# A change to a kernel

A Trainium2 kernel in Tile for eight cores. Each change is traced through the code before it is run; then its result is given, and at the end why.

## The inputs

From the reference program:

~~~python
kernel_name = 'mk_adj_ffn_d1_adj_r2_20ecc3'
~~~

The reference program's inputs, by name, type and shape, before any split over the cores:

~~~text
x: bfloat16 [128, 128, 128]
adj: bfloat16 [128, 128, 128]
L0_gnn_e_weight: bfloat16 [128, 128]
L0_gnn_Wx: bfloat16 [128, 128]
L0_gnn_Wh: bfloat16 [128, 128]
L0_gnn_b: bfloat16 [128]
L0_ffn_gate_w: bfloat16 [128, 16]
L0_ffn_gate_b: bfloat16 [16]
L0_ffn_w1: bfloat16 [16, 128, 256]
L0_ffn_b1: bfloat16 [16, 256]
L0_ffn_w2: bfloat16 [16, 256, 128]
L0_ffn_b2: bfloat16 [16, 128]
L0_ffn_gamma: bfloat16 [128]
L0_ffn_beta: bfloat16 [128]
~~~

## The kernel

This version passes the check below.

~~~python
import contextlib
from concourse import mybir, masks
import concourse.bass as bass
BF = mybir.dt.bfloat16
F32 = mybir.dt.float32
ALU = mybir.AluOpType
ACTF = mybir.ActivationFunctionType
ENG = mybir.EngineType
NB = 16
L = 128
D = 128
NE = 16
S = 8
NCH = L // S
SP_ = 32
NA = 10
NXP = 5
NSEM = 16
def input_shard_spec():
    cores = ("core_a", "core_b", "hbm")
    return {"x": (cores, None, None), "adj": (cores, None, None)}
def kernel(tc, ins, outs):
    nc = tc.nc
    x, adj = ins["x"], ins["adj"]
    out = outs[0]
    st = contextlib.ExitStack()
    with st:
        st.enter_context(tc.manual_schedule())
        cst = st.enter_context(tc.tile_pool(name="cst", bufs=1))
        wk = st.enter_context(tc.tile_pool(name="wk", bufs=3))
        big = st.enter_context(tc.tile_pool(name="big", bufs=3))
        hp = st.enter_context(tc.tile_pool(name="hp", bufs=5))
        dr = st.enter_context(tc.tile_pool(name="dr", bufs=3, space=bass.MemoryType.DRAM))
        ppx = st.enter_context(tc.tile_pool(name="ppx", bufs=2, space=bass.MemoryType.PSUM))
        ppz = st.enter_context(tc.tile_pool(name="ppz", bufs=3, space=bass.MemoryType.PSUM))
        ppo = st.enter_context(tc.tile_pool(name="ppo", bufs=2, space=bass.MemoryType.PSUM))
        ppt = st.enter_context(tc.tile_pool(name="ppt", bufs=1, space=bass.MemoryType.PSUM))
        x_l = cst.tile([128, NB, D], BF, name="x_l")
        g_l = cst.tile([128, NB, L], BF, name="g_l")
        ew = cst.tile([128, 128], BF, name="ew")
        wx = cst.tile([128, 128], BF, name="wx")
        wh = cst.tile([128, 128], BF, name="wh")
        bvec = cst.tile([128, 1], BF, name="bvec")
        gw = cst.tile([128, NE], BF, name="gw")
        b2 = cst.tile([128, D], BF, name="b2")
        gam = cst.tile([128, D], BF, name="gam")
        bet = cst.tile([128, D], BF, name="bet")
        gbt = cst.tile([128, NE], BF, name="gbt")
        w1 = cst.tile([128, NE, 256], BF, name="w1")
        w1a = cst.tile([128, NE, 256], BF, name="w1a")
        x_t = cst.tile([128, NCH, D], BF, name="x_t")
        w2 = cst.tile([128, NE, 2, D], BF, name="w2")
        def ld_x(c):
            def f():
                nc.sync.dma_start(out=x_t[:, c, :], in_=x[:, c * S:(c + 1) * S, :].rearrange("b t d -> b (t d)"))
            return f
        for q in range(4):
            bs = slice(q * 4, q * 4 + 4)
            nc.sync.dma_start(out=x_l[:, bs, :], in_=x[bs].rearrange("b l d -> l b d"))
            nc.sync.dma_start(out=g_l[:, bs, :], in_=adj[bs].rearrange("b l d -> l b d"))
        nc.scalar.dma_start(out=ew[:], in_=ins["L0_gnn_e_weight"][:, :])
        nc.scalar.dma_start(out=wx[:], in_=ins["L0_gnn_Wx"][:, :])
        warm = cst.tile([128, 1], F32, name="warm")
        nc.vector.memset(warm[:], 0.0)
        nc.scalar.activation(warm[:], warm[:], ACTF.Tanh)
        nc.sync.dma_start(out=bvec[:], in_=ins["L0_gnn_b"][:].rearrange("(p o) -> p o", o=1))
        nc.sync.dma_start(out=wh[:], in_=ins["L0_gnn_Wh"][:, :])
        nc.sync.dma_start(out=gw[:], in_=ins["L0_ffn_gate_w"][:, :])
        for c in range(8):
            ld_x(c)()
        nc.sync.dma_start(out=w1[:], in_=ins["L0_ffn_w1"].rearrange("e h f -> h e f"))
        nc.sync.dma_start(out=w1a[127:128, :, :], in_=ins["L0_ffn_b1"].rearrange("(o e) f -> o e f", o=1))
        nc.sync.dma_start(out=gbt[:], in_=ins["L0_ffn_gate_b"][:].partition_broadcast(128))
        nc.sync.dma_start(out=bet[:], in_=ins["L0_ffn_beta"][:].partition_broadcast(128))
        for c in range(8, NCH):
            ld_x(c)()
        nc.sync.dma_start(out=w2[:], in_=ins["L0_ffn_w2"].rearrange("e (a p) h -> p e a h", p=128))
        nc.vector.memset(b2[:], 0.0)
        nc.sync.dma_start(out=b2[0:NE, :], in_=ins["L0_ffn_b2"][:, :])
        nc.sync.dma_start(out=gam[:], in_=ins["L0_ffn_gamma"][:].partition_broadcast(128))
        idf = cst.tile([128, 128], F32, name="idf")
        masks.make_identity(nc, idf[:])
        half = cst.tile([128, 4], F32, name="half")
        nc.gpsimd.memset(half[:], 0.5)
        nhalf = cst.tile([128, 1], F32, name="nhalf")
        nc.gpsimd.memset(nhalf[:], -0.5)
        h0 = cst.tile([128, NB], BF, name="h0")
        nc.vector.memset(h0[:], 0.0)
        ones = cst.tile([128, 512], BF, name="ones")
        nc.vector.memset(ones[:], 1.0)
        Gp = [cst.tile([128, 128], BF, name=f"Gp{i}") for i in range(2)]
        xa = [cst.tile([128, 128], BF, name=f"xa{i}") for i in range(2)]
        for i in range(2):
            nc.vector.memset(Gp[i][:], 0.0)
            nc.vector.memset(xa[i][:], 1.0)
        cmat = cst.tile([128, 128], BF, name="cmat")
        nc.vector.tensor_scalar(cmat[:], idf[:], 1.0 / 128, None, ALU.subtract)
        idb = cst.tile([128, 128], BF, name="idb")
        nc.vector.tensor_copy(idb[:], idf[:])
        amat = cst.tile([128, 128], BF, name="amat")
        nc.gpsimd.affine_select(out=amat[:], in_=idb[:], compare_op=ALU.is_ge, fill=-1.0, base=126,
                                pattern=[[0, 128]], channel_multiplier=-1)
        rmat = cst.tile([128, 128], BF, name="rmat")
        nc.vector.tensor_copy(rmat[:], idb[:])
        nc.vector.memset(rmat[:, 127:128], -1.0)
        nc.gpsimd.affine_select(out=rmat[:], in_=rmat[:], compare_op=ALU.is_ge, fill=0.0, base=126,
                                pattern=[[0, 128]], channel_multiplier=-1)
        bdiag = cst.tile([128, 128], BF, name="bdiag")
        igh = cst.tile([128, 128 + NE], BF, name="igh")
        nc.vector.tensor_copy(igh[:, 0:128], idf[:])
        gl = cst.tile([128, NE], BF, name="gl")
        W = cst.tile([128, 128], BF, name="W")
        xT = cst.tile([128, NCH, 128], BF, name="xT")
        P_sb = cst.tile([128, L, NB], BF, name="P_sb")
        def rsq(o, v):
            nc.gpsimd.tensor_scalar(o, v, 1e-5, None, ALU.add)
            nc.gpsimd.tensor_tensor(o, o, nhalf[:], ALU.pow)
        pst = {}
        def fuse_w():
            p_e = ppt.tile([128, 128], F32, name="pt", tag="pt")
            nc.tensor.matmul(p_e[:], lhsT=ew[:], rhs=cmat[:], start=True, stop=True)
            ewT = cst.tile([128, 128], BF, name="ewT")
            nc.scalar.copy(ewT[:], p_e[:])
            p_w = ppt.tile([128, 128], F32, name="pt", tag="pt")
            nc.tensor.matmul(p_w[:], lhsT=ewT[:], rhs=wx[:], start=True, stop=True)
            nc.scalar.copy(W[:], p_w[:])
        def prep_stats(q):
            mv = wk.tile([128, 4, 2], F32, name="mv", bufs=4)
            sums = wk.tile([128, 4], F32, name="sums", bufs=4)
            rs = wk.tile([128, 4], F32, name="rs", bufs=4)
            pst[q] = mv, sums, rs
            stt = wk.tile([128, 4, 6], F32, name="stt", bufs=4)
            for j in range(4):
                nc.vector.bn_stats(stt[:, j, :], x_l[:, q * 4 + j, :])
            for j in range(4):
                nc.vector.bn_aggr(mv[:, j, :], stt[:, j, :])
            nc.gpsimd.tensor_scalar(rs[:], mv[:, :, 1], 1e-5, None, ALU.add)
            nc.gpsimd.tensor_tensor(rs[:], rs[:], half[:], ALU.pow)
            for j in range(4):
                junk = wk.tile([128, L], BF, name="junk")
                nc.scalar.activation(junk[:], g_l[:, q * 4 + j, :], ACTF.Copy, accum_out=sums[:, j:j + 1])
        def prep_agg(q):
            bs = slice(q * 4, q * 4 + 4)
            mv, sums, rs = pst[q]
            ri = wk.tile([128, 4], F32, name="ri", bufs=4)
            nc.vector.scalar_tensor_tensor(ri[:], sums[:], 1e-7, rs[:], ALU.max, ALU.mult)
            rr = wk.tile([128, 4], F32, name="rr", bufs=4)
            nc.vector.reciprocal(rr[:], ri[:])
            pz = ppz.tile([128, 4, 128], F32, name="pz", tag="pz")
            xs = wk.tile([128, 4, D], BF, name="xs", bufs=4)
            nc.vector.tensor_tensor(xs[:], x_l[:, bs, :], rr[:].unsqueeze(2).to_broadcast([128, 4, D]), ALU.mult)
            for j in range(4):
                nc.tensor.matmul(pz[:, j, :], lhsT=xs[:, j, :], rhs=g_l[:, q * 4 + j, :], start=True, stop=True)
            if q < 3:
                nc.scalar.copy(P_sb[:, :, bs], pz[:].rearrange("p b m -> p m b"))
            else:
                nc.scalar.copy(P_sb[:, 0:SP_, bs], pz[:, :, 0:SP_].rearrange("p b m -> p m b"))
                nc.vector.tensor_copy(P_sb[:, SP_:, bs], pz[:, :, SP_:].rearrange("p b m -> p m b"))
        yT = {}
        psx = {}
        def scan_bias(k):
            def f():
                p = ppx.tile([128, SP_, NB], F32, name="px", tag="px")
                psx[k] = p
                nc.tensor.matmul(p[:], lhsT=bdiag[:], rhs=ones[:], start=True, stop=False, skip_group_check=True)
            return f
        def scan_pre(k, lo=0, hi=SP_):
            def f():
                nc.tensor.matmul(psx[k][:, lo:hi, :], lhsT=W[:], rhs=P_sb[:, k * SP_ + lo:k * SP_ + hi, :],
                                 start=False, stop=False, skip_group_check=True)
            return f
        prep_stats(0)
        prep_stats(1)
        fuse_w()
        prep_agg(0)
        prep_stats(2)
        prep_agg(1)
        prep_stats(3)
        nc.vector.tensor_scalar(bdiag[:], idf[:], bvec[:, 0:1], None, ALU.mult)
        scan_bias(0)()
        prep_agg(2)
        prep_agg(3)
        units = []
        def add(key, fn):
            units.append((key, len(units), fn))
        def aug_gate():
            p = ppt.tile([128, NE], F32, name="pt", tag="pt")
            nc.tensor.matmul(p[:], lhsT=cmat[:], rhs=gw[:], start=True, stop=True)
            nc.vector.tensor_copy(igh[:, 128:], p[:])
            nc.vector.tensor_tensor(gl[:], p[:], igh[:, 128:], ALU.subtract)
        def aug_w1(e):
            def f():
                p = ppz.tile([128, 256], F32, name="pz", tag="pz")
                nc.tensor.matmul(p[:], lhsT=amat[:], rhs=w1[:, e, :], start=True, stop=True)
                nc.vector.tensor_copy(w1a[0:127, e, :], p[0:127, :])
            return f
        def tr_x(i):
            def f():
                p = ppz.tile([128, 4, 128], BF, name="pz", tag="pz")
                for j in range(4):
                    nc.tensor.transpose(p[:, j, :], x_t[:, 4 * i + j, :], idb[:])
                nc.vector.tensor_copy(xT[:, 4 * i:4 * i + 4, :], p[:])
            return f
        def scan_step(t):
            def f():
                c, tl = divmod(t, S)
                if tl == 0:
                    yT[c] = big.tile([128, NB, S], BF, name="yT", bufs=5)
                if t == 0:
                    hprev = h0[:]
                else:
                    pc, ptl = divmod(t - 1, S)
                    hprev = yT[pc][:, :, ptl]
                ps = psx[t // SP_][:, t % SP_, :]
                nc.tensor.matmul(ps, lhsT=wh[:], rhs=hprev, start=False, stop=True, skip_group_check=True)
            return f
        def scan_act(t):
            def f():
                c, tl = divmod(t, S)
                nc.scalar.activation(yT[c][:, :, tl], psx[t // SP_][:, t % SP_, :], ACTF.Tanh)
            return f
        TF = 5.0
        G8 = TF / 8
        ev = [dr.tile([8, 128, D], BF, name=f"ev{c}", bufs=1) for c in range(NCH)]
        osb = [cst.tile([128, D], BF, name=f"osb{c}") for c in range(NCH)]
        env = {c: {} for c in range(NCH)}
        cc = st.enter_context(tc.collective(replica_groups=[list(range(8))],
                                            shared_outs=[e[:] for e in ev], sems=NSEM))
        def stage_a(c, ab):
            e_ = env[c]
            def a0():
                p = ppt.tile([128, 128 + NE], F32, name="pt", tag="pt")
                yf = yT[c][:].rearrange("p b t -> p (b t)")
                pg = p[:, 128:]
                nc.tensor.matmul(p[:], lhsT=yf, rhs=igh[:], start=True, stop=False, skip_group_check=True)
                nc.tensor.matmul(pg, lhsT=yf, rhs=gl[:], start=False, stop=False, skip_group_check=True)
                nc.tensor.matmul(pg, lhsT=xT[:, c, :], rhs=igh[:, 128:], start=False, stop=False, skip_group_check=True)
                nc.tensor.matmul(pg, lhsT=xT[:, c, :], rhs=gl[:], start=False, stop=True, skip_group_check=True)
                e_["p"] = p
            def a1():
                x1 = e_["x1"] = wk.tile([128, D], F32, name="x1", bufs=3)
                nc.vector.tensor_tensor(x1[:], e_["p"][:, 0:128], x_t[:, c, :], ALU.add)
            def a1b():
                pg = e_["pg"] = wk.tile([128, NE], F32, name="pg")
                nc.scalar.copy(pg[:], e_["p"][:, 128:])
            def a2():
                stt = e_["st"] = wk.tile([128, 6], F32, name="st1")
                nc.vector.bn_stats(stt[:], e_["x1"][:])
            def a3():
                mv = e_["mv"] = wk.tile([128, 2], F32, name="mv1")
                nc.vector.bn_aggr(mv[:], e_["st"][:])
            def a4():
                r = e_["r"] = wk.tile([128, 1], F32, name="r1")
                rsq(r[:], e_["mv"][:, 1:2])
            def a4b():
                e_["x1b"] = wk.tile([128, D], F32, name="x1b", bufs=6)
                nc.gpsimd.tensor_tensor(e_["x1b"][:], e_["x1"][:], bet[:], ALU.add)
            def a5():
                lg = e_["lg"] = wk.tile([128, NE], F32, name="lg")
                nc.vector.scalar_tensor_tensor(lg[:], e_["pg"][:], e_["r"][:, 0:1], gbt[:], ALU.mult, ALU.add)
            def a6():
                mx = e_["mx"] = wk.tile([128, 8], F32, name="mx")
                nc.vector.max(mx[:], e_["lg"][:])
            def a7():
                nc.vector.tensor_scalar(xa[c % 2][:, 0:127], e_["x1"][:, 0:127], e_["mv"][:, 0:1], e_["r"][:, 0:1],
                                        ALU.subtract, ALU.mult)
            def a8():
                ctr = e_["ctr"] = wk.tile([128, 1], F32, name="ctr")
                mx = e_["mx"]
                nc.vector.tensor_scalar(ctr[:], mx[:, 0:1], mx[:, 1:2], -0.5, ALU.add, ALU.mult)
            def a9():
                msk = e_["msk"] = wk.tile([128, NE], F32, name="msk")
                nc.vector.tensor_scalar(msk[:], e_["lg"][:], e_["mx"][:, 1:2], 0.5, ALU.is_ge, ALU.mult)
            def a10():
                th = e_["th"] = wk.tile([128, NE], F32, name="th")
                nc.scalar.activation(th[:], e_["lg"][:], ACTF.Tanh, bias=e_["ctr"][:, 0:1])
            def a11():
                nc.vector.scalar_tensor_tensor(Gp[c % 2][:, 0:NE], e_["th"][:], 1.0, e_["msk"][:], ALU.add, ALU.mult)
            def a12():
                p2 = ppt.tile([128, 128], BF, name="pt", tag="pt")
                nc.tensor.transpose(p2[:], xa[c % 2][:], idb[:])
                e_["p2"] = p2
            def a13():
                e_["xaT"] = big.tile([128, 128], BF, name="xaT", bufs=5)
                nc.scalar.copy(e_["xaT"][:], e_["p2"][:])
            def a14():
                p = ppt.tile([128, 128], BF, name="pt", tag="pt")
                nc.tensor.transpose(p[:], Gp[c % 2][:], idb[:])
                e_["p3"] = p
            def a15():
                e_["GT"] = big.tile([128, 128], BF, name="GT", bufs=5)
                nc.vector.tensor_copy(e_["GT"][:], e_["p3"][:])
            def a16():
                wbc = e_["wbc"] = big.tile([128, NE, 128], BF, name="wbc", bufs=3)
                scr = dr.tile([NE, 128], BF, name="scr")
                nc.sync.dma_start(out=scr[:], in_=e_["GT"][0:NE, :])
                nc.sync.dma_start(out=wbc[:].rearrange("p e t -> p (e t)"),
                                  in_=scr[:].rearrange("e t -> (e t)").partition_broadcast(128))
            fast = ((0.05, a0), (0.4, a1), (0.38, a1b), (0.65, a2), (0.95, a3), (1.15, a4), (1.9, a4b), (2.1, a5),
                    (2.35, a6), (2.4, a7), (2.7, a8), (2.75, a9), (2.95, a10), (2.9, a12), (3.2, a13), (3.4, a11),
                    (3.6, a14), (3.8, a15), (4.1, a16))
            slots = ((3.3, a0), (4.0, a1), (3.7, a1b), (4.65, a2), (5.0, a3), (5.2, a4), (7.8, a4b), (7.15, a5),
                     (7.5, a6), (7.65, a7), (8.1, a8), (8.3, a9), (9.04, a10), (8.4, a12), (9.4, a13), (10.0, a11),
                     (10.4, a14), (10.9, a15), (11.3, a16))
            for (d, f), (ds, _) in zip(fast, slots):
                add(ab + d if c < 3 else slot(8 * (c - 3) + ds), f)
        def XS(c, i):
            def f():
                if i == 0:
                    env[c]["xs"] = big.tile([128, NA, 128], BF, name="xse", bufs=3)
                en, a, b = ((nc.gpsimd, 0, 2), (nc.gpsimd, 2, NXP), (nc.vector, NXP, NA))[i]
                en.tensor_tensor(env[c]["xs"][:, a:b, :], env[c]["wbc"][:, a:b, :],
                                 env[c]["xaT"][:].unsqueeze(1).to_broadcast([128, b - a, 128]), ALU.mult)
            return f
        ga = []
        for i in range(0, NA, 2):
            ga.append(("A", [(i, 0), (i, 1), (i + 1, 0), (i + 1, 1)]))
        d0 = NA
        gd = [("D", [(d0 + k, 0) for k in range(4)]), ("D", [(d0 + k, 1) for k in range(4)]),
              ("D", [(d0 + 4, 0), (d0 + 5, 0), (d0 + 4, 1), (d0 + 5, 1)])]
        groups = [gd[0], ga[0], gd[1], ga[1], ga[2], gd[2], ga[3], ga[4]]
        def Z(c, g, k):
            def f():
                kind, blk = groups[g]
                e_ = env[c]
                if k == 0:
                    e_["pz", g] = ppz.tile([128, 4, 128], F32, name="pz", tag="pz")
                    e_["h", g] = hp.tile([128, 4, 128], BF, name="h")
                pz, h = e_["pz", g], e_["h", g]
                lo, hi = 2 * k, 2 * k + 2
                for j in range(lo, hi):
                    e, f_ = blk[j]
                    rhs = e_["xaT"][:] if kind == "D" else e_["xs"][:, e, :]
                    nc.tensor.matmul(pz[:, j, :], lhsT=w1a[:, e, f_ * 128:(f_ + 1) * 128], rhs=rhs,
                                     start=True, stop=True)
            return f
        def RELU(c, g, k):
            def f():
                kind, blk = groups[g]
                e_ = env[c]
                pz, h = e_["pz", g], e_["h", g]
                e0 = blk[0][0]
                if kind == "A":
                    nc.scalar.activation(h[:, 2 * k:2 * k + 2, :], pz[:, 2 * k:2 * k + 2, :], ACTF.Relu)
                elif blk[0][1] != blk[3][1]:
                    nc.vector.scalar_tensor_tensor(h[:, 2 * k:2 * k + 2, :], pz[:, 2 * k:2 * k + 2, :], 0.0,
                                                   e_["wbc"][:, e0:e0 + 2, :], ALU.max, ALU.mult)
                elif k == 0:
                    nc.vector.scalar_tensor_tensor(h[:], pz[:], 0.0, e_["wbc"][:, e0:e0 + 4, :], ALU.max, ALU.mult)
            return f
        def M2(c, g, k):
            def f():
                kind, blk = groups[g]
                e_ = env[c]
                if g == 0 and k == 0:
                    e_["po"] = ppo.tile([128, D], F32, name="po")
                po = e_["po"][:]
                if g == 0 and k == 0:
                    nc.tensor.matmul(po, lhsT=e_["GT"][:], rhs=b2[:], start=True, stop=False, skip_group_check=True)
                    nc.tensor.matmul(po, lhsT=e_["xaT"][:], rhs=rmat[:], start=False, stop=False,
                                     skip_group_check=True)
                h = e_["h", g]
                for j in (2 * k, 2 * k + 1):
                    e, f_ = blk[j]
                    nc.tensor.matmul(po, lhsT=h[:, j, :], rhs=w2[:, e, f_, :],
                                     start=False, stop=(g == 7 and j == 3), skip_group_check=True)
            return f
        def stage_o(c, lb):
            e_ = env[c]
            def l0():
                y2 = e_["y2"] = wk.tile([128, D], F32, name="y2")
                nc.scalar.copy(y2[:], e_["po"][:])
            def l1():
                stt = e_["st2"] = wk.tile([128, 6], F32, name="st2")
                nc.vector.bn_stats(stt[:], e_["y2"][:])
            def l2():
                mv = e_["mv2"] = wk.tile([128, 2], F32, name="mv2")
                nc.vector.bn_aggr(mv[:], e_["st2"][:])
            def l3():
                r = e_["r2"] = wk.tile([128, 1], F32, name="r2")
                rsq(r[:], e_["mv2"][:, 1:2])
            def l4():
                o1 = e_["o1"] = wk.tile([128, D], F32, name="o1")
                nc.vector.scalar_tensor_tensor(o1[:], e_["y2"][:], e_["mv2"][:, 0:1], gam[:],
                                               ALU.subtract, ALU.mult)
            def l5():
                nc.vector.scalar_tensor_tensor(osb[c][:], e_["o1"][:], e_["r2"][:, 0:1], e_["x1b"][:],
                                               ALU.mult, ALU.add)
            for d, f in ((11.3, l0), (12.35, l1), (13.05, l2), (13.35, l4), (14.6, l3), (16.6, l5), (17.3, SEND(c)),
                         (26, STORE(c))):
                add(lb + G8 * d, f)
        pend = {}
        def SEND(c):
            def f():
                k = c * NSEM // NCH
                pend[k] = pend.get(k, 0) + cc.remote_dma_broadcast_einops(
                    ev[c][:], osb[c][:], remote_sem=cc.sems[k], repeat="R p f -> S R p f")
                if c == NCH - 1 or (c + 1) * NSEM // NCH != k:
                    cc.wait_inc(cc.sems[k], pend[k], acquire=[ev[d][:] for d in range(NCH) if d * NSEM // NCH == k])
            return f
        def STORE(c):
            def f():
                nc.sync.dma_start(out=out[:, c * S:(c + 1) * S, :].rearrange("n t d -> n (t d)"),
                                  in_=ev[c][:].rearrange("r (b t) d -> (r b) (t d)", t=S))
            return f
        T0 = 0.455
        f0 = S * T0 + 9.8
        n0 = int(f0 / T0)
        def slot(x):
            return f0 + G8 * x
        def ts(n):
            return n * T0 if n <= n0 else slot(n - n0 + 0.47)
        add(-0.5, scan_pre(0, 0, 8))
        add(-0.1, scan_pre(0, 8, SP_))
        add(-0.05, aug_gate)
        for i in range(4):
            add(0.1 + i * 2.5, tr_x(i))
        for i in range(16):
            add((1.5 + i * 0.45), aug_w1((i + 10) % 16))
        for k in range(1, L // SP_):
            add(ts(k * SP_) - 6, scan_bias(k))
            add(ts(k * SP_) - 5, scan_pre(k))
        for t in range(L):
            add(ts(t), scan_step(t))
            add(ts(t) + (0.2 if t <= n0 else 0.41 * G8), scan_act(t))
        for c in range(NCH):
            fb = f0 + c * TF
            ab = ts((c + 1) * S) + 0.35 * min(c, 2)
            stage_a(c, ab)
            for i in range(2):
                add(max(ab + 9.0, fb - 5 * G8) + 0.9 * i, XS(c, i))
            add(fb + 2.2 * G8, XS(c, 2))
            for g in range(8):
                for k in range(2):
                    add(fb + G8 * (g + 1.02 + 0.42 * k), RELU(c, g, k))
                    add(fb + G8 * (g + k / 2), Z(c, g, k))
                    add(fb + G8 * (g + 3.25 + k / 2), M2(c, g, k))
            stage_o(c, fb)
        units.sort(key=lambda u: (u[0], u[1]))
        for _, _, fn in units:
            fn()
~~~

## The check

Each version is built for the chip and then run in the instruction-level simulator with its race detector on. The run must end, and the outputs must be finite and agree with the reference within bounds. A version can fail by a data race, a semaphore race, a deadlock, NaN or inf, wrong values, a read of memory that it has not written, or a refusal by the build. The simulator fills memory that was never written with NaN and refuses most reads of bytes that still belong to an earlier tile. Tile gives a tile its slot at its first write; tiles of one tag take their slots in the order in which the code first writes them, while other ready work may be reordered; a deadlock over slots is found when the kernel is built. The race detector takes semaphore waits and drains, with what follows from them, as order. Queue order serves between TensorE's matmuls and transposes, except in the row-tile case below; on another engine it does not order a compute instruction's write after an earlier compute instruction's read, whatever the distance. It also counts as data races, when nothing orders them, two engines on one PSUM bank and 32-partition quadrant, reads included; two matmuls from different row tiles of one tiling mode into one bank and quadrant; and two Pool instructions in which different Q7 cores both read or both write the same 16 partitions, the cores being counted from each operand's start partition. A wait on an engine's compute instruction covers its earlier compute instructions. Most reads of SBUF or PSUM bytes last written under another tensor's name are refused, padding included.

## Change 1, to the kernel above

~~~diff
--- before.py
+++ after.py
@@ -63,21 +63,21 @@
         warm = cst.tile([128, 1], F32, name="warm")
         nc.vector.memset(warm[:], 0.0)
         nc.scalar.activation(warm[:], warm[:], ACTF.Tanh)
+        nc.sync.dma_start(out=wh[:], in_=ins["L0_gnn_Wh"][:, :])
         nc.sync.dma_start(out=bvec[:], in_=ins["L0_gnn_b"][:].rearrange("(p o) -> p o", o=1))
-        nc.sync.dma_start(out=wh[:], in_=ins["L0_gnn_Wh"][:, :])
+        nc.sync.dma_start(out=w1[:], in_=ins["L0_ffn_w1"].rearrange("e h f -> h e f"))
         nc.sync.dma_start(out=gw[:], in_=ins["L0_ffn_gate_w"][:, :])
-        for c in range(8):
+        for c in range(4):
             ld_x(c)()
-        nc.sync.dma_start(out=w1[:], in_=ins["L0_ffn_w1"].rearrange("e h f -> h e f"))
         nc.sync.dma_start(out=w1a[127:128, :, :], in_=ins["L0_ffn_b1"].rearrange("(o e) f -> o e f", o=1))
         nc.sync.dma_start(out=gbt[:], in_=ins["L0_ffn_gate_b"][:].partition_broadcast(128))
         nc.sync.dma_start(out=bet[:], in_=ins["L0_ffn_beta"][:].partition_broadcast(128))
-        for c in range(8, NCH):
-            ld_x(c)()
         nc.sync.dma_start(out=w2[:], in_=ins["L0_ffn_w2"].rearrange("e (a p) h -> p e a h", p=128))
         nc.vector.memset(b2[:], 0.0)
         nc.sync.dma_start(out=b2[0:NE, :], in_=ins["L0_ffn_b2"][:, :])
         nc.sync.dma_start(out=gam[:], in_=ins["L0_ffn_gamma"][:].partition_broadcast(128))
+        for c in range(4, 8):
+            ld_x(c)()
         idf = cst.tile([128, 128], F32, name="idf")
         masks.make_identity(nc, idf[:])
         half = cst.tile([128, 4], F32, name="half")
@@ -180,53 +180,111 @@
         scan_bias(0)()
         prep_agg(2)
         prep_agg(3)
-        units = []
-        def add(key, fn):
-            units.append((key, len(units), fn))
+        units, room, left = [], {}, {}
+        LAT = {"PE": 230, "ACT": 210, "DVE": 190, "POOL": 130, "SP": 0}
+        COLD = 14000
+        def add(name, eng, dur, prio, fn, deps=(), lat=None, make=(), use=()):
+            units.append(dict(name=name, eng=eng, dur=dur, prio=prio, fn=fn, deps=list(deps),
+                              lat=LAT[eng] if lat is None else lat, make=list(make), use=list(use), idx=len(units)))
+        def plan(free):
+            done, where, pend = {}, {}, {e: [] for e in free}
+            names = {u["name"] for u in units}
+            avail = {p: [0] * n for p, n in room.items()}
+            for u in units:
+                assert all(d in names for d in u["deps"]), u
+                pend[u["eng"]].append(u)
+            for e in pend:
+                pend[e].sort(key=lambda u: (u["prio"], u["idx"]))
+            order = []
+            while any(pend.values()):
+                best = None
+                for e, q in pend.items():
+                    for u in q[:240]:
+                        if any(d not in done for d in u["deps"]):
+                            continue
+                        t = max([free[e]] + [done[d] for d in u["deps"]])
+                        if any(not avail[p] for p, _, _ in u["make"]):
+                            continue
+                        t = max([t] + [min(avail[p]) for p, _, _ in u["make"]])
+                        t = max(t, free[e])
+                        k = (t, u["prio"], u["idx"])
+                        if best is None or k < best[0]:
+                            best = (k, u)
+                assert best is not None, "no unit can start"
+                (t, _, _), u = best
+                e = u["eng"]
+                pend[e].remove(u)
+                for p, inst, n in u["make"]:
+                    avail[p].remove(min(avail[p]))
+                    left[inst] = [n, p, 0]
+                dur = u["dur"] * (1.7 if e == "PE" and t < COLD else 1)
+                free[e] = t + dur
+                end = t + dur + u["lat"]
+                done[u["name"]] = end
+                for inst in u["use"]:
+                    r = left[inst]
+                    r[0] -= 1
+                    r[2] = max(r[2], end)
+                    if r[0] == 0:
+                        avail[r[1]].append(r[2])
+                order.append((t, len(order), u))
+            order.sort(key=lambda o: o[:2])
+            return order
+        room.update(pz=3, pt=1, po=2, h=6, xs=3, wbc=5, px=1)
+        left["px", 0] = [SP_, "px", 0]
         def aug_gate():
             p = ppt.tile([128, NE], F32, name="pt", tag="pt")
             nc.tensor.matmul(p[:], lhsT=cmat[:], rhs=gw[:], start=True, stop=True)
             nc.vector.tensor_copy(igh[:, 128:], p[:])
             nc.vector.tensor_tensor(gl[:], p[:], igh[:, 128:], ALU.subtract)
+        env = {c: {} for c in range(NCH)}
+        tmp = {}
         def aug_w1(e):
-            def f():
-                p = ppz.tile([128, 256], F32, name="pz", tag="pz")
-                nc.tensor.matmul(p[:], lhsT=amat[:], rhs=w1[:, e, :], start=True, stop=True)
-                nc.vector.tensor_copy(w1a[0:127, e, :], p[0:127, :])
-            return f
+            def mm():
+                tmp["aug", e] = ppz.tile([128, 256], F32, name="pz", tag="pz")
+                nc.tensor.matmul(tmp["aug", e][:], lhsT=amat[:], rhs=w1[:, e, :], start=True, stop=True)
+            def ev():
+                nc.scalar.copy(w1a[0:127, e, :], tmp["aug", e][0:127, :])
+            i = (e - NA) % NE
+            add(("aug", e), "PE", 125, 200 + i * 500, mm, make=[("pz", ("aug", e), 1)])
+            add(("w1a", e), "ACT", 263, 500 + i * 500, ev, [("aug", e)], use=[("aug", e)])
         def tr_x(i):
-            def f():
-                p = ppz.tile([128, 4, 128], BF, name="pz", tag="pz")
+            def mm():
+                p = tmp["trx", i] = ppz.tile([128, 4, 128], BF, name="pz", tag="pz")
                 for j in range(4):
                     nc.tensor.transpose(p[:, j, :], x_t[:, 4 * i + j, :], idb[:])
-                nc.vector.tensor_copy(xT[:, 4 * i:4 * i + 4, :], p[:])
-            return f
-        def scan_step(t):
-            def f():
+            def ev():
+                nc.vector.tensor_copy(xT[:, 4 * i:4 * i + 4, :], tmp["trx", i][:])
+            at = 9000 + 6000 * i if i else -100
+            deps = [("ld", c) for c in range(4 * i, 4 * i + 4) if c >= 8] + ([("s", 18)] if i else [])
+            add(("trx", i), "PE", 264, at, mm, deps, make=[("pz", ("trx", i), 1)])
+            add(("xT", i), "DVE", 331, at, ev, [("trx", i)], use=[("trx", i)])
+        def scan_units():
+            for k in range(1, L // SP_):
+                at = 454 * SP_ * k
+                add(("sb", k), "PE", 263, at - 6000, scan_bias(k), make=[("px", ("px", k), SP_)])
+                add(("sp", k), "PE", 263, at - 6000, scan_pre(k), [("sb", k)])
+            def step(t):
                 c, tl = divmod(t, S)
-                if tl == 0:
-                    yT[c] = big.tile([128, NB, S], BF, name="yT", bufs=5)
-                if t == 0:
-                    hprev = h0[:]
-                else:
+                def mm():
+                    if tl == 0:
+                        yT[c] = cst.tile([128, NB, S], BF, name=f"yT{c}")
                     pc, ptl = divmod(t - 1, S)
-                    hprev = yT[pc][:, :, ptl]
-                ps = psx[t // SP_][:, t % SP_, :]
-                nc.tensor.matmul(ps, lhsT=wh[:], rhs=hprev, start=False, stop=True, skip_group_check=True)
-            return f
-        def scan_act(t):
-            def f():
-                c, tl = divmod(t, S)
-                nc.scalar.activation(yT[c][:, :, tl], psx[t // SP_][:, t % SP_, :], ACTF.Tanh)
-            return f
-        TF = 5.0
-        G8 = TF / 8
+                    hprev = yT[pc][:, :, ptl] if t else h0[:]
+                    nc.tensor.matmul(psx[t // SP_][:, t % SP_, :], lhsT=wh[:], rhs=hprev, start=False, stop=True,
+                                     skip_group_check=True)
+                def act():
+                    nc.scalar.activation(yT[c][:, :, tl], psx[t // SP_][:, t % SP_, :], ACTF.Tanh)
+                k = t // SP_
+                add(("s", t), "PE", 25, -1000 + t, mm, ([("y", t - 1)] if t else []) + ([("sp", k)] if k else []))
+                add(("y", t), "ACT", 64, -1000 + t, act, [("s", t)], use=[("px", k)])
+            for t in range(L):
+                step(t)
         ev = [dr.tile([8, 128, D], BF, name=f"ev{c}", bufs=1) for c in range(NCH)]
         osb = [cst.tile([128, D], BF, name=f"osb{c}") for c in range(NCH)]
-        env = {c: {} for c in range(NCH)}
         cc = st.enter_context(tc.collective(replica_groups=[list(range(8))],
                                             shared_outs=[e[:] for e in ev], sems=NSEM))
-        def stage_a(c, ab):
+        def stage_a(c, at):
             e_ = env[c]
             def a0():
                 p = ppt.tile([128, 128 + NE], F32, name="pt", tag="pt")
@@ -238,72 +296,85 @@
                 nc.tensor.matmul(pg, lhsT=xT[:, c, :], rhs=gl[:], start=False, stop=True, skip_group_check=True)
                 e_["p"] = p
             def a1():
-                x1 = e_["x1"] = wk.tile([128, D], F32, name="x1", bufs=3)
+                x1 = e_["x1"] = wk.tile([128, D], F32, name="x1", bufs=5)
                 nc.vector.tensor_tensor(x1[:], e_["p"][:, 0:128], x_t[:, c, :], ALU.add)
             def a1b():
-                pg = e_["pg"] = wk.tile([128, NE], F32, name="pg")
+                pg = e_["pg"] = wk.tile([128, NE], F32, name="pg", bufs=5)
                 nc.scalar.copy(pg[:], e_["p"][:, 128:])
             def a2():
-                stt = e_["st"] = wk.tile([128, 6], F32, name="st1")
+                stt = e_["st"] = wk.tile([128, 6], F32, name="st1", bufs=5)
                 nc.vector.bn_stats(stt[:], e_["x1"][:])
             def a3():
-                mv = e_["mv"] = wk.tile([128, 2], F32, name="mv1")
+                mv = e_["mv"] = wk.tile([128, 2], F32, name="mv1", bufs=5)
                 nc.vector.bn_aggr(mv[:], e_["st"][:])
             def a4():
-                r = e_["r"] = wk.tile([128, 1], F32, name="r1")
+                r = e_["r"] = wk.tile([128, 1], F32, name="r1", bufs=5)
                 rsq(r[:], e_["mv"][:, 1:2])
             def a4b():
-                e_["x1b"] = wk.tile([128, D], F32, name="x1b", bufs=6)
+                e_["x1b"] = wk.tile([128, D], F32, name="x1b", bufs=8)
                 nc.gpsimd.tensor_tensor(e_["x1b"][:], e_["x1"][:], bet[:], ALU.add)
             def a5():
-                lg = e_["lg"] = wk.tile([128, NE], F32, name="lg")
+                lg = e_["lg"] = wk.tile([128, NE], F32, name="lg", bufs=5)
                 nc.vector.scalar_tensor_tensor(lg[:], e_["pg"][:], e_["r"][:, 0:1], gbt[:], ALU.mult, ALU.add)
             def a6():
-                mx = e_["mx"] = wk.tile([128, 8], F32, name="mx")
+                mx = e_["mx"] = wk.tile([128, 8], F32, name="mx", bufs=5)
                 nc.vector.max(mx[:], e_["lg"][:])
             def a7():
                 nc.vector.tensor_scalar(xa[c % 2][:, 0:127], e_["x1"][:, 0:127], e_["mv"][:, 0:1], e_["r"][:, 0:1],
                                         ALU.subtract, ALU.mult)
             def a8():
-                ctr = e_["ctr"] = wk.tile([128, 1], F32, name="ctr")
+                ctr = e_["ctr"] = wk.tile([128, 1], F32, name="ctr", bufs=5)
                 mx = e_["mx"]
                 nc.vector.tensor_scalar(ctr[:], mx[:, 0:1], mx[:, 1:2], -0.5, ALU.add, ALU.mult)
             def a9():
-                msk = e_["msk"] = wk.tile([128, NE], F32, name="msk")
+                msk = e_["msk"] = wk.tile([128, NE], F32, name="msk", bufs=5)
                 nc.vector.tensor_scalar(msk[:], e_["lg"][:], e_["mx"][:, 1:2], 0.5, ALU.is_ge, ALU.mult)
             def a10():
-                th = e_["th"] = wk.tile([128, NE], F32, name="th")
+                th = e_["th"] = wk.tile([128, NE], F32, name="th", bufs=5)
                 nc.scalar.activation(th[:], e_["lg"][:], ACTF.Tanh, bias=e_["ctr"][:, 0:1])
             def a11():
                 nc.vector.scalar_tensor_tensor(Gp[c % 2][:, 0:NE], e_["th"][:], 1.0, e_["msk"][:], ALU.add, ALU.mult)
             def a12():
-                p2 = ppt.tile([128, 128], BF, name="pt", tag="pt")
-                nc.tensor.transpose(p2[:], xa[c % 2][:], idb[:])
-                e_["p2"] = p2
+                e_["p2"] = ppt.tile([128, 128], BF, name="pt", tag="pt")
+                nc.tensor.transpose(e_["p2"][:], xa[c % 2][:], idb[:])
             def a13():
-                e_["xaT"] = big.tile([128, 128], BF, name="xaT", bufs=5)
+                e_["xaT"] = big.tile([128, 128], BF, name="xaT", bufs=8)
                 nc.scalar.copy(e_["xaT"][:], e_["p2"][:])
             def a14():
-                p = ppt.tile([128, 128], BF, name="pt", tag="pt")
-                nc.tensor.transpose(p[:], Gp[c % 2][:], idb[:])
-                e_["p3"] = p
+                e_["p3"] = ppt.tile([128, 128], BF, name="pt", tag="pt")
+                nc.tensor.transpose(e_["p3"][:], Gp[c % 2][:], idb[:])
             def a15():
-                e_["GT"] = big.tile([128, 128], BF, name="GT", bufs=5)
+                e_["GT"] = big.tile([128, 128], BF, name="GT", bufs=8)
                 nc.vector.tensor_copy(e_["GT"][:], e_["p3"][:])
             def a16():
-                wbc = e_["wbc"] = big.tile([128, NE, 128], BF, name="wbc", bufs=3)
-                scr = dr.tile([NE, 128], BF, name="scr")
-                nc.sync.dma_start(out=scr[:], in_=e_["GT"][0:NE, :])
+                e_["scr"] = dr.tile([NE, 128], BF, name="scr")
+                nc.sync.dma_start(out=e_["scr"][:], in_=e_["GT"][0:NE, :])
+            def a17():
+                wbc = e_["wbc"] = big.tile([128, NE, 128], BF, name="wbc", bufs=5)
                 nc.sync.dma_start(out=wbc[:].rearrange("p e t -> p (e t)"),
-                                  in_=scr[:].rearrange("e t -> (e t)").partition_broadcast(128))
-            fast = ((0.05, a0), (0.4, a1), (0.38, a1b), (0.65, a2), (0.95, a3), (1.15, a4), (1.9, a4b), (2.1, a5),
-                    (2.35, a6), (2.4, a7), (2.7, a8), (2.75, a9), (2.95, a10), (2.9, a12), (3.2, a13), (3.4, a11),
-                    (3.6, a14), (3.8, a15), (4.1, a16))
-            slots = ((3.3, a0), (4.0, a1), (3.7, a1b), (4.65, a2), (5.0, a3), (5.2, a4), (7.8, a4b), (7.15, a5),
-                     (7.5, a6), (7.65, a7), (8.1, a8), (8.3, a9), (9.04, a10), (8.4, a12), (9.4, a13), (10.0, a11),
-                     (10.4, a14), (10.9, a15), (11.3, a16))
-            for (d, f), (ds, _) in zip(fast, slots):
-                add(ab + d if c < 3 else slot(8 * (c - 3) + ds), f)
+                                  in_=e_["scr"][:].rearrange("e t -> (e t)").partition_broadcast(128))
+            def A(n, eng, dur, fn, deps, **kw):
+                add((n, c), eng, dur, at, fn, [(d, c) for d in deps], **kw)
+            add(("a0", c), "PE", 150, at, a0, [("y", c * S + S - 1), ("xT", c // 4)], make=[("pt", ("p", c), 2)])
+            A("a1", "DVE", 202, a1, ["a0"], use=[("p", c)])
+            A("a2", "DVE", 202, a2, ["a1"])
+            A("a3", "DVE", 75, a3, ["a2"])
+            A("a4", "POOL", 781, a4, ["a3"])
+            A("a1b", "ACT", 64, a1b, ["a1"], use=[("p", c)])
+            A("a5", "DVE", 146, a5, ["a4", "a1b"])
+            A("a6", "DVE", 85, a6, ["a5"])
+            add(("a7", c), "DVE", 256, at, a7, [("a4", c)] + ([("a12", c - 2)] if c > 1 else []))
+            A("a8", "DVE", 130, a8, ["a6"])
+            A("a9", "DVE", 138, a9, ["a6"])
+            A("a10", "ACT", 200, a10, ["a8"])
+            add(("a11", c), "DVE", 85, at, a11, [("a10", c), ("a9", c)] + ([("a14", c - 2)] if c > 1 else []))
+            A("a14", "PE", 66, a14, ["a11"], make=[("pt", ("p3", c), 1)])
+            A("a15", "DVE", 131, a15, ["a14"], use=[("p3", c)])
+            A("a16", "SP", 600, a16, ["a15"], lat=2000)
+            A("a17", "SP", 600, a17, ["a16"], lat=3400, make=[("wbc", ("wbc", c), 6)])
+            A("a12", "PE", 66, a12, ["a7"], make=[("pt", ("p2", c), 1)])
+            A("a13", "ACT", 158, a13, ["a12"], use=[("p2", c)])
+            A("a4b", "POOL", 381, a4b, ["a1", "a4"])
         def XS(c, i):
             def f():
                 if i == 0:
@@ -325,27 +396,26 @@
                 e_ = env[c]
                 if k == 0:
                     e_["pz", g] = ppz.tile([128, 4, 128], F32, name="pz", tag="pz")
-                    e_["h", g] = hp.tile([128, 4, 128], BF, name="h")
-                pz, h = e_["pz", g], e_["h", g]
-                lo, hi = 2 * k, 2 * k + 2
-                for j in range(lo, hi):
+                for j in (2 * k, 2 * k + 1):
                     e, f_ = blk[j]
                     rhs = e_["xaT"][:] if kind == "D" else e_["xs"][:, e, :]
-                    nc.tensor.matmul(pz[:, j, :], lhsT=w1a[:, e, f_ * 128:(f_ + 1) * 128], rhs=rhs,
+                    nc.tensor.matmul(e_["pz", g][:, j, :], lhsT=w1a[:, e, f_ * 128:(f_ + 1) * 128], rhs=rhs,
                                      start=True, stop=True)
             return f
         def RELU(c, g, k):
             def f():
                 kind, blk = groups[g]
                 e_ = env[c]
+                if k == 0:
+                    e_["h", g] = hp.tile([128, 4, 128], BF, name="h", bufs=6)
                 pz, h = e_["pz", g], e_["h", g]
                 e0 = blk[0][0]
                 if kind == "A":
                     nc.scalar.activation(h[:, 2 * k:2 * k + 2, :], pz[:, 2 * k:2 * k + 2, :], ACTF.Relu)
-                elif blk[0][1] != blk[3][1]:
+                elif g == 5:
                     nc.vector.scalar_tensor_tensor(h[:, 2 * k:2 * k + 2, :], pz[:, 2 * k:2 * k + 2, :], 0.0,
                                                    e_["wbc"][:, e0:e0 + 2, :], ALU.max, ALU.mult)
-                elif k == 0:
+                else:
                     nc.vector.scalar_tensor_tensor(h[:], pz[:], 0.0, e_["wbc"][:, e0:e0 + 4, :], ALU.max, ALU.mult)
             return f
         def M2(c, g, k):
@@ -365,77 +435,84 @@
                     nc.tensor.matmul(po, lhsT=h[:, j, :], rhs=w2[:, e, f_, :],
                                      start=False, stop=(g == 7 and j == 3), skip_group_check=True)
             return f
-        def stage_o(c, lb):
+        def stage_f(c, at):
+            for i, (eng, dur) in enumerate((("POOL", 590), ("POOL", 866), ("DVE", 402))):
+                add(("xs", i, c), eng, dur, at - 1500, XS(c, i),
+                    [("a17", c), ("a13", c)] + ([("xs", 0, c)] if i else []),
+                    make=[] if i else [("xs", ("xs", c), 5)], use=[("wbc", c)])
+            for g, (kind, blk) in enumerate(groups):
+                slot = at + 625 * g
+                es = sorted({e for e, _ in blk})
+                deps = [("w1a", e) for e in es] if c == 0 else []
+                if kind == "A":
+                    deps += [("xs", 0 if e < 2 else 1 if e < NXP else 2, c) for e in es]
+                for k in range(2):
+                    add(("z", g, k, c), "PE", 132, slot + 312 * k, Z(c, g, k), [("a13", c)] + deps +
+                        ([("z", g, 0, c)] if k else []), make=[] if k else [("pz", ("pz", g, c), 2)],
+                        use=[("xs", c)] if kind == "A" and k else [])
+                one = kind == "D" and g != 5
+                for k in range(1 if one else 2):
+                    add(("re", g, k, c), "ACT" if kind == "A" else "DVE",
+                        264 if kind == "A" else 602 if one else 335, slot + 640 + 262 * k, RELU(c, g, k),
+                        [("z", g, 1, c)] + ([("a17", c)] if kind == "D" else []) + ([("re", g, 0, c)] if k else []),
+                        make=[] if k else [("h", ("h", g, c), 2)],
+                        use=([("pz", g, c)] * (2 if one else 1)) + ([("wbc", c)] if kind == "D" and (one or k) else []))
+                for k in range(2):
+                    add(("m2", g, k, c), "PE", 132 if g or k else 264, slot + 2030 + 312 * k, M2(c, g, k),
+                        [("re", g, 0 if one else 1, c)] + ([("a15", c)] if g == 0 else []) +
+                        ([("m2", g, 0, c)] if k else [("m2", g - 1, 1, c)] if g else []),
+                        make=[("po", ("po", c), 1)] if g == 0 and k == 0 else [], use=[("h", g, c)])
+        def stage_o(c, at):
             e_ = env[c]
             def l0():
-                y2 = e_["y2"] = wk.tile([128, D], F32, name="y2")
-                nc.scalar.copy(y2[:], e_["po"][:])
+                e_["y2"] = wk.tile([128, D], F32, name="y2")
+                nc.scalar.copy(e_["y2"][:], e_["po"][:])
             def l1():
-                stt = e_["st2"] = wk.tile([128, 6], F32, name="st2")
-                nc.vector.bn_stats(stt[:], e_["y2"][:])
+                e_["st2"] = wk.tile([128, 6], F32, name="st2")
+                nc.vector.bn_stats(e_["st2"][:], e_["y2"][:])
             def l2():
-                mv = e_["mv2"] = wk.tile([128, 2], F32, name="mv2")
-                nc.vector.bn_aggr(mv[:], e_["st2"][:])
+                e_["mv2"] = wk.tile([128, 2], F32, name="mv2")
+                nc.vector.bn_aggr(e_["mv2"][:], e_["st2"][:])
             def l3():
-                r = e_["r2"] = wk.tile([128, 1], F32, name="r2")
-                rsq(r[:], e_["mv2"][:, 1:2])
+                e_["r2"] = wk.tile([128, 1], F32, name="r2")
+                rsq(e_["r2"][:], e_["mv2"][:, 1:2])
             def l4():
-                o1 = e_["o1"] = wk.tile([128, D], F32, name="o1")
-                nc.vector.scalar_tensor_tensor(o1[:], e_["y2"][:], e_["mv2"][:, 0:1], gam[:],
+                e_["o1"] = wk.tile([128, D], F32, name="o1")
+                nc.vector.scalar_tensor_tensor(e_["o1"][:], e_["y2"][:], e_["mv2"][:, 0:1], gam[:],
                                                ALU.subtract, ALU.mult)
             def l5():
                 nc.vector.scalar_tensor_tensor(osb[c][:], e_["o1"][:], e_["r2"][:, 0:1], e_["x1b"][:],
                                                ALU.mult, ALU.add)
-            for d, f in ((11.3, l0), (12.35, l1), (13.05, l2), (13.35, l4), (14.6, l3), (16.6, l5), (17.3, SEND(c)),
-                         (26, STORE(c))):
-                add(lb + G8 * d, f)
-        pend = {}
-        def SEND(c):
-            def f():
-                k = c * NSEM // NCH
-                pend[k] = pend.get(k, 0) + cc.remote_dma_broadcast_einops(
-                    ev[c][:], osb[c][:], remote_sem=cc.sems[k], repeat="R p f -> S R p f")
-                if c == NCH - 1 or (c + 1) * NSEM // NCH != k:
-                    cc.wait_inc(cc.sems[k], pend[k], acquire=[ev[d][:] for d in range(NCH) if d * NSEM // NCH == k])
-            return f
-        def STORE(c):
-            def f():
+            def send():
+                inc = cc.remote_dma_broadcast_einops(ev[c][:], osb[c][:], remote_sem=cc.sems[c],
+                                                     repeat="R p f -> S R p f")
+                cc.wait_inc(cc.sems[c], inc, acquire=[ev[c][:]])
+            def store():
                 nc.sync.dma_start(out=out[:, c * S:(c + 1) * S, :].rearrange("n t d -> n (t d)"),
                                   in_=ev[c][:].rearrange("r (b t) d -> (r b) (t d)", t=S))
-            return f
-        T0 = 0.455
-        f0 = S * T0 + 9.8
-        n0 = int(f0 / T0)
-        def slot(x):
-            return f0 + G8 * x
-        def ts(n):
-            return n * T0 if n <= n0 else slot(n - n0 + 0.47)
-        add(-0.5, scan_pre(0, 0, 8))
-        add(-0.1, scan_pre(0, 8, SP_))
-        add(-0.05, aug_gate)
-        for i in range(4):
-            add(0.1 + i * 2.5, tr_x(i))
-        for i in range(16):
-            add((1.5 + i * 0.45), aug_w1((i + 10) % 16))
-        for k in range(1, L // SP_):
-            add(ts(k * SP_) - 6, scan_bias(k))
-            add(ts(k * SP_) - 5, scan_pre(k))
-        for t in range(L):
-            add(ts(t), scan_step(t))
-            add(ts(t) + (0.2 if t <= n0 else 0.41 * G8), scan_act(t))
+            add(("l0", c), "ACT", 158, at, l0, [("m2", 7, 1, c)], use=[("po", c)])
+            add(("l1", c), "DVE", 202, at, l1, [("l0", c)])
+            add(("l2", c), "DVE", 75, at, l2, [("l1", c)])
+            add(("l3", c), "POOL", 781, at, l3, [("l2", c)])
+            add(("l4", c), "DVE", 263, at, l4, [("l2", c)])
+            add(("l5", c), "DVE", 263, at, l5, [("l3", c), ("l4", c), ("a4b", c)])
+            add(("send", c), "POOL", 955, at, send, [("l5", c)] + ([("send", c - 1)] if c else []), lat=4500)
+            add(("st", c), "SP", 600, at + 8000, store, [("send", c)] + ([("st", c - 1)] if c else []))
+        scan_pre(0, 0, 8)()
+        scan_pre(0, 8, SP_)()
+        tr_x(0)
+        aug_gate()
+        for i in range(1, 4):
+            tr_x(i)
+        for c in range(8, NCH):
+            add(("ld", c), "SP", 600, 11000 + 600 * (c - 8), ld_x(c), lat=2500)
+        for e in range(NE):
+            aug_w1(e)
+        scan_units()
         for c in range(NCH):
-            fb = f0 + c * TF
-            ab = ts((c + 1) * S) + 0.35 * min(c, 2)
-            stage_a(c, ab)
-            for i in range(2):
-                add(max(ab + 9.0, fb - 5 * G8) + 0.9 * i, XS(c, i))
-            add(fb + 2.2 * G8, XS(c, 2))
-            for g in range(8):
-                for k in range(2):
-                    add(fb + G8 * (g + 1.02 + 0.42 * k), RELU(c, g, k))
-                    add(fb + G8 * (g + k / 2), Z(c, g, k))
-                    add(fb + G8 * (g + 3.25 + k / 2), M2(c, g, k))
-            stage_o(c, fb)
-        units.sort(key=lambda u: (u[0], u[1]))
-        for _, _, fn in units:
-            fn()
+            at = 13000 + 5000 * c
+            stage_a(c, at - 13000)
+            stage_f(c, at)
+            stage_o(c, at + 7500)
+        for _, _, u in plan({"PE": 0, "ACT": 200, "DVE": 600, "POOL": 0, "SP": 7500}):
+            u["fn"]()
~~~

### Trace

1. The diff, in order.
- Loads: `wh`, `w1` go earlier on SP; `ld_x` keeps chunks 0 to 7 in the preamble, 4 to 7 last; chunks 8 to 15 become planned units.
- `add`/`plan`: float sort keys become a list scheduler with counted rooms pz 3, pt 1, po 2, h 6, xs 3, wbc 5, px 1.
- `aug_w1`: evacuation moves from DVE to ACT, touching tag `pz` and `w1a[0:127]`. `tr_x` is split into PE and DVE units.
- Scan: `yT` goes from 5 rotating slots to 16 `cst` tiles; `px` is counted.
- `stage_a`: deeper `wk`/`big` bufs; the DMA pair splits into `a16`, `a17`; `wbc` gets 5.
- `Z`/`RELU`: `h` is made in RELU, bufs 6. New `stage_f` dependency lists.
- `stage_o`, send, store: per-chunk `cc.sems[c]`, `cc.wait_inc`, store unit.

2. Moved loads. `tr_x` for i=0,1 reads `x_t` chunks 0 to 7, all loaded in the preamble. For i=2,3 the deps hold `("ld", c)` for c>=8, so those DMAs are traced before the transposes. `a1` reads `x_t[:, c, :]` after `a0`, which depends on `("xT", c // 4)`. `w1` is loaded before `aug_w1`; row 127 of `w1a` still comes from the `b1` DMA and rows 0 to 126 from the copy. Every byte has its writer traced before its reader.

3. Does `plan` emit a consistent order? Each unit starts at `t >= done[d]`, and `done` is start plus a positive `dur` plus `lat`. After `order.sort(key=lambda o: o[:2])`, a dependency has a strictly smaller t. A counted slot is re-made only at `t >= r[2]`, the largest end of its uses, so all uses are traced before the new first write. Counted tags therefore cannot form a slot cycle.

4. Are the use counts right? A low count would free a slot early, a high one never.
- wbc: make 6. Uses: three XS units, D groups 0 and 2 once each, and g=5 at k=1: 6.
- xs: make 5. Five A groups use it at k=1: 5.
- pz in Z: make 2. A `one` group lists it twice in its only RELU; the others once in each of two: 2.
- h: make 2, two M2 units. po: 1, `l0`. p: 2, `a1` and `a1b`; p2 and p3: 1 each.
- px: 32, `y` of 32 steps. Block 0 is seeded by `left["px", 0] = [SP_, "px", 0]` with one free room, which makes the two ppx bufs.
All agree, and each make precedes its uses through a dependency.

5. PSUM space: ppx 2, ppz 3, ppo 2, ppt 1, giving 8 banks of 2 KiB; `px` is 32*16*4 = 2048 bytes. This is unchanged. SBUF growth: `yT` 16*256 instead of 5*256, two more `wbc` at 4096 bytes, one `h` at 1024, and small tiles. That is roughly 15 KiB on a total near 120 KiB, far from the limit.

6. Uncounted tags: can a later tile be first written before the earlier one's last read is traced? `scr` comes from `dr`, a DRAM pool with bufs=3; if its tiles rotated through three slots, the order to look at would be `a16(c+3)` against `a17(c)`. `a16` needs only `a15`, but `a17` may sit waiting for wbc. A scan step costs about 25+230+64+210 = 529, so a chunk takes about 4.2 us; `a16` of chunk c ends near 11+4.2c. PE work per chunk is about 4.8 us, so FFN advances near 5 us a chunk from about 15 us, and wbc(c-5) is released near 5c-5. For c=5 that is 20 against 32; for c=15 it is 70 against 74. `a17` is hardly delayed, while the crossing would need about three chunks, 12 us. By estimate the spacing keeps `a17(c)` ahead of `a16(c+3)`.

7. `x1b`, 8 slots: `a4b(c+8)` against `l5(c)`. `l5(c)` lands near 27+5c, `a4b(c+8)` near 40+4.2c. At c=0, 27 against 40; at the last reuse, c=7, 62 against about 70. The margin is about 7 us, the smallest found. `xaT` and `GT`, also 8, are read last inside the FFN, before `l5`, so they have more. `x1`, `lg`, `mv1` and others have 5 slots and live only within stage A, whose units carry the low priority 5000*c. `y2`, `o1`, `r2` with 3 live under one chunk period. No crossing shows, though the exact plan is not computed by hand.

8. Can the greedy planner strand itself, tripping `"no unit can start"`? Z of D groups needs only `a13`, so g=0,2,5 of chunk 0 may take all three pz before `a17(0)`. `a17(0)` needs only a free wbc room, so their RELUs run and release pz. Could six D-group h tiles, chunk c and c+1, starve chunk c's A groups? M2 of g=0 needs only its own RELU, `a15` and a po room, freeing one h; then g=1 needs an h for its RELU and can take that one. Its M2 frees it again for g=3, and so on. The chain drains provided chunk c+1 does not take the freed h first, and c+1 has then already got its D tiles. The starvation question closes on that chain. The 240-unit window starts with the 128 scan units by priority and still shows over 100 others on PE.

9. Accumulation. `po` gets `start=True` only at g=0,k=0, and the M2 chain `[("m2", g - 1, 1, c)]` keeps g order; the last is g=7, j=3. `px` is opened by `scan_bias(k)`, then `scan_pre`, then `s`, each tied by dependency. The Trainium skill says a `first_mm` clears written bits over the whole bank; each Z region is a single complete matmul, so nothing accumulates there that could be lost.

10. Shared `xa[c % 2]` and `Gp[c % 2]`: `a7` depends on `a12(c-2)`, `a11` on `a14(c-2)`, so the transpose of the earlier chunk is traced before the overwrite and Tile orders the pair. Column 127 of `xa` stays 1.0, and `Gp` columns past 16 stay 0. Correct values.

11. Bank sharing between engines: ACT `a1b` and DVE `a1` both read the `pt` bank; Tile serializes same-bank pairs within a tensor. RELU k=0 now follows `("z", g, 1, c)`. The ACT copy of `[0:127]` from PSUM to bf16 SBUF is legal, since ScalarE reads PSUM and writes SBUF.

12. Semaphores: 16 chunks and 16 sems gave k=c before, so `cc.sems[c]` is the same mapping, with one increment and one wait each. `("send", c - 1)` and `("st", c - 1)` keep one order on every core, so the cross-core waits have no cycle.

13. Weighing. Nothing found fails. The riskiest places are the uncounted rotations, `x1b` at 8 slots above all, closed by the scan's pace of about 4.2 us per chunk against `l5`; the counted tags are closed by `t = max([t] + [min(avail[p]) ...])`. The residual danger is a slot deadlock or planner assertion at build. The forecast is a pass.

Verdict before the run: it passes the check (chance of passing: 82 in 100).

### Result

The version passed the check.

## Why change 1 passed

A near version deadlocked:

~~~text
concourse.bass_interp.DeadlockException: Deadlock detected!
Tile px_438 (needed by I-439, InstMatmult from kernel.py::165) is waiting for a slot of tag 'px' (without tag= or offset=, a tile's tag is its name) of pool 'ppx' (bufs=2); all of that tag's slots are held by px_329, px_412.
If the tiles on a line above must be live at the same time, raise bufs= for their tag or give some of them another tag.
Core 0, ins I-444, InstMatmult from kernel.py::244 deadlocked waiting for instruction I-439, InstMatmult from kernel.py::165 to start in instruction I-444
[cut]
~~~

From that version to this one:

~~~diff
--- before.py
+++ after.py
@@ -231,5 +231,6 @@
             order.sort(key=lambda o: o[:2])
             return order
-        room.update(pz=3, pt=1, po=2, h=6, xs=3, wbc=5, px=2)
+        room.update(pz=3, pt=1, po=2, h=6, xs=3, wbc=5, px=1)
+        left["px", 0] = [SP_, "px", 0]
         def aug_gate():
             p = ppt.tile([128, NE], F32, name="pt", tag="pt")
@@ -277,5 +278,5 @@
                 k = t // SP_
                 add(("s", t), "PE", 25, -1000 + t, mm, ([("y", t - 1)] if t else []) + ([("sp", k)] if k else []))
-                add(("y", t), "ACT", 64, -1000 + t, act, [("s", t)], use=[("px", k)] if k else [])
+                add(("y", t), "ACT", 64, -1000 + t, act, [("s", t)], use=[("px", k)])
             for t in range(L):
                 step(t)
~~~

The place most open to breaking is tag `px`. Pool `ppx` has two slots, and `scan_bias(0)` fills one before planning begins, so only one is free for block 1. The line `room.update(pz=3, pt=1, po=2, h=6, xs=3, wbc=5, px=1)` states that one free slot. `left["px", 0] = [SP_, "px", 0]` enters block 0 as a holder, and `use=[("px", k)]` on every `("y", t)` counts its 32 Tanh reads. `("sb", 2)` can then be placed only at or after the end of step 31's Tanh.

The near version had `px=2` and `use=[("px", k)] if k else []`. Its planner saw two free slots beside the uncounted block 0, so nothing held `("sb", 2)` behind block 0's steps. Its message shows the effect: `px_438`, needed by I-439, a matmul, waits while `px_329` and `px_412` hold both slots, and I-444, another matmul, waits for I-439 to start. Counted from the hunk headers, line 165 is the matmul of `scan_bias`, the only maker of `px` tiles, and line 244 the matmul of `aug_w1`; in order of creation, then, `px_329` is block 0, `px_412` block 1 and I-444 a PE instruction queued behind the third bias matmul; block 0's remaining steps then cannot run and free its slot. The rule that a tile waits at its first write for a slot comes from the message and the stated check.

On a chip. No chip run of this version is shown, and a pass in the simulator leaves that open.

The trace in hindsight. The forecast was right. Step 4 decided it: it recounts the uses and names the seeded `("px", 0)` and the single free room; step 3 supplies the ordering rule. Step 12 reaches a true conclusion, that the waits have no cycle, but its "one increment and one wait each" is loose: `cc.wait_inc` by default executes nothing; later accesses to `acquire=[ev[c][:]]`, here the store, wait for the count. Its mapping k=c is right, since NSEM = NCH = 16. Steps 6 and 7 rest on estimated times rather than on a dependency, and step 5's "near 120 KiB" was not added up. Step 8 argued the `h` chain without running the plan, and its "Z of D groups needs only `a13`" is false for chunk 0, where `deps` adds `("w1a", e)` for each expert of the group. The pass settles these doubts for the build: no planner assertion, no slot deadlock, no space refusal.

To carry over. When a planner models pool slots by counts, check that tiles written before planning and still used by planned units are seeded as holders with their full number of those uses, and that the free room equals `bufs` minus those tiles.
